# A change to a kernel

A Trainium2 kernel in raw Bass. Each change is traced through the code before it is run; then its result is given, and at the end why.

## The inputs

From the reference program:

~~~python
kernel_name = 'mk_adaln_ffn_d1_seqx_r8_fa4d2c'
_drawn_inputs = setup_inputs
def setup_inputs(seed: int=0):
    np.random.seed(seed)
    _w = jnp.asarray
    def _rec_inputs():
        import jax
        import jax.numpy as jnp
        _rk = jax.random.key(seed)
        x = -0.000125 + 0.9999 * jax.random.normal(jax.random.fold_in(_rk, 1), (128, 32, 512), jnp.float32)
        _lenS = 32 - jax.random.randint(jax.random.fold_in(_rk, 7), (128,), 0, max(1, 32 // 4) + 1, jnp.int32)
        _lenS2 = 32 - jax.random.randint(jax.random.fold_in(_rk, 8), (128,), 0, max(1, 32 // 4) + 1, jnp.int32)
        cond_128 = 0.0061147 + 1.02565 * jax.random.normal(jax.random.fold_in(_rk, 11), (128, 128), jnp.float32)
        fside_S_0 = -0.022604 + 0.987366 * jax.random.normal(jax.random.fold_in(_rk, 12), (32,), jnp.float32)
        return (x, cond_128, fside_S_0)
    x, cond_128, fside_S_0 = _rec_inputs()
    def _L0_cond_setup():
        import jax, jax.numpy as jnp
        import numpy as np
        from jax import lax
        N, C_IN, L = (32, 32, 512)
        C_OUT, K, GROUPS = (32, 9, 4)
        C_DIM, PAD, STRIDE = (128, 4, 1)
        key = jax.random.key(seed)
        k1, k2, k3, k4, k5 = jax.random.split(key, 5)
        x = jax.random.normal(k1, (N, C_IN, L), dtype=jnp.float32)
        c = jax.random.normal(k2, (N, C_DIM), dtype=jnp.float32)
        weight = jax.random.normal(k3, (C_OUT, C_IN // GROUPS, K), dtype=jnp.float32)
        c_weight = jax.random.normal(k4, (C_OUT, C_DIM), dtype=jnp.float32)
        bias = jax.random.normal(k5, (C_OUT,), dtype=jnp.float32)
        return {'x': x, 'c': c, 'weight': weight, 'c_weight': c_weight, 'bias': bias}
    _L0_cond_all = _L0_cond_setup()
    _L0_cond_in = {k: v for k, v in _L0_cond_all.items() if k in ('weight', 'c_weight')}
    del _L0_cond_all
    def _L0_ffn_setup():
        import jax, jax.numpy as jnp
        import numpy as np
        D = 512
        F = 1376
        B, S = (4, 256)
        key = jax.random.key(seed)
        k_x, k_g, k_u, k_d = jax.random.split(key, 4)
        scale = 0.02
        return {'x': jax.random.normal(k_x, (B, S, D), dtype=jnp.float32), 'W_gate': jax.random.normal(k_g, (F, D), dtype=jnp.float32) * scale, 'W_up': jax.random.normal(k_u, (F, D), dtype=jnp.float32) * scale, 'W_down': jax.random.normal(k_d, (D, F), dtype=jnp.float32) * scale}
    _L0_ffn_all = _L0_ffn_setup()
    _L0_ffn_in = {k: v for k, v in _L0_ffn_all.items() if k in ('W_gate', 'W_up', 'W_down')}
    del _L0_ffn_all
    return {'x': x, 'cond_128': cond_128, 'fside_S_0': fside_S_0, 'L0_cond_weight': _L0_cond_in['weight'], 'L0_cond_c_weight': _L0_cond_in['c_weight'], 'L0_ffn_W_gate': _L0_ffn_in['W_gate'], 'L0_ffn_W_up': _L0_ffn_in['W_up'], 'L0_ffn_W_down': _L0_ffn_in['W_down']}
def setup_inputs(seed=0):
    import zlib
    import numpy as np
    out = dict(_drawn_inputs(seed))
    spreads = {}
    factors = {}
    for name, (base, spread) in spreads.items():
        noise = np.random.default_rng([zlib.crc32(name.encode()), seed]).standard_normal(out[name].shape)
        drawn = base * np.exp(spread * noise) if base else spread * noise
        out[name] = jnp.asarray(drawn.astype(out[name].dtype))
    for name, factor in factors.items():
        out[name] = (out[name] * factor).astype(out[name].dtype)
    return out
~~~

## The kernel

This version passes the check below. Parts that the changes do not touch are left out, as marked.

~~~python
from contextlib import ExitStack
import concourse.bass as bass
from concourse import mybir
F32 = mybir.dt.float32
F32R = mybir.dt.float32r
BF16 = mybir.dt.bfloat16
ALU = mybir.AluOpType
ACT = mybir.ActivationFunctionType
P = 128
def adaln_ffn(nc, x, cond, bias, conv_w, ctx_w, w_gate, w_up, w_down, out):
    N, CH, L = x.shape
    _, CG, TAPS = conv_w.shape
    F = w_gate.shape[0]
    G = CH // CG
    PAD = TAPS // 2
    R = P // CG
    KC = L // P
    JJ = P // R
    WB = 4
    STEPS = L // R // WB
    TOK = WB * P
    OB = TOK // N
# ... lines 23 to 25 left out
    HALO = TAPS - 1
    QN = HALO + R
    TB0 = (R - HALO) * CG
    ROW = L + PAD
    CPG = STEPS + 1
    LD = 16
# ... lines 32 to 35 left out
    KINDS = 7
    RAW_A1, RAW_A2, K_S2, K_S1, K_S3, RAW_B2, K_S4 = range(KINDS)
# ... lines 38 to 48 left out
    NG = 3
# ... lines 50 to 73 left out
    with ExitStack() as ctx:
        def sb(name, shape, dt=F32, stack=ctx):
            return stack.enter_context(nc.sbuf_tensor(name, shape, dt))
        def sem(name):
            return ctx.enter_context(nc.semaphore(name))
        saved = nc.dram_tensor("saved", [SAVED, P, TOK], F32, kind="Internal").ap()
        g_all = sb("g_all", [P, FC, 2, TOK])
        hc_hi = sb("hc_hi", [P, KINDS, 2, TOK], F32R)
        hc_lo = sb("hc_lo", [P, KINDS, 2, TOK], F32R)
# ... lines 83 to 87 left out
        g_hi = sb("g_hi", [P, NG, TOK], F32R)
        g_lo = sb("g_lo", [P, NG, TOK], F32R)
        stage = sb("stage", [P, 2, KC, TOK])
        mix = sb("mix", [P, 6, TOK])
        w_nat = sb("w_nat", [P, NNAT, ROW])
        xt_hi = sb("xt_hi", [P, (2 * WB + 1) * P], F32R)
        xt_lo = sb("xt_lo", [P, (2 * WB + 1) * P], F32R)
        x_in = sb("x_in", [P, CG, P])
        x_blk = sb("x_blk", [P, WB, R, CG])
# ... lines 97 to 103 stand in the diff
        tb_hi = sb("tb_hi", [P, P], F32R)
        tb_lo = sb("tb_lo", [P, P], F32R)
        ident = sb("ident", [P, P])
# ... lines 107 to 109 left out
        x_first = g_all[:, 0:KC - 1, :, :].rearrange("p i a t -> p i (a t)").rearrange("p i (c l) -> p i c l", c=CG)
        win_first = g_all[:, 3:3 + KC, :, :].rearrange("p i a t -> p i (a t)").rearrange("p i (w n) -> p i w n", w=JJ)
        s_first = {K_S1: g_all[:, 7, :, :], K_S2: g_all[:, 8, :, :], K_S3: g_all[:, 9, :, :], K_S4: g_all[:, 10, :, :]}
        blk_first = copy0.rearrange("n (b r c) -> n b r c", b=WB, r=R)
        res = g_all[:, 8:10, :, :].rearrange("p a b t -> p (a b) t")
        ctx_w_rep = res[:, 0, :].rearrange("d (g p o) -> d g p o", g=G, p=R)
        cond_nat = res[:, 1, 0:P]
        cond_t = res[:, 1, P:2 * P]
        ctx_w_nat = res[0:CH, 1, 256:384]
# ... lines 119 to 124 stand in the diff
        banks = [ctx.enter_context(nc.psum_tensor(f"bank{n}", [P, TOK], F32)) for n in range(8)]
        chain_ps = (banks[0], banks[1])
        second_ps, third_ps = banks[2], banks[3]
        xt_ps, conv_ps, gate_ps, up_ps = banks[4:8]
        setup_a, setup_b = banks[1], banks[2]
        def acc(half, tt):
            return banks[4 + tt] if half == 0 else banks[tt]
# ... lines 132 to 138 stand in the diff
        ctx_mm = sem("ctx_mm")
        toep_mm = sem("toep_mm")
        bias_loaded = sem("bias_loaded")
        ctx_done = sem("ctx_done")
        toep_done = sem("toep_done")
# ... lines 144 to 149 stand in the diff
        t_done = [sem(f"t{i + 1}_done") for i in range(4)]
        w_hi_done = sem("w_hi_done")
        w_made = [sem(f"w_made{k}") for k in range(KINDS)]
# ... lines 153 to 160 left out
        x_blocked = sem("x_blocked")
# ... lines 162 to 166 left out
        conv_done = sem("conv_done")
        conv_out = sem("conv_out")
        staged = [[sem(f"staged{half}_{i}") for i in range(KC)] for half in range(2)]
        s_done = {k: sem(f"s_done{k}") for k in (K_S1, K_S2, K_S3, K_S4)}
# ... lines 171 to 202 left out
        def slot_w(s, part, q, w):
            at = (2 * part + q) * P
# ... lines 205 to 216 left out
            return x_first[:, i - 1] if grp == 0 and i > 0 else x_in[:]
        def blocks(grp, k):
            return blk_first if grp == 0 and k % 2 == 1 else x_blk
# ... lines 220 to 226 stand in the diff
            return third_ps if grp == 0 and k % 2 == 0 else conv_ps
        def windows(grp, i):
            return win_first[:, i] if grp == 0 else win
        def terms(w_hi, w_lo, v_hi, v_lo):
            return ((w_hi, v_hi), (w_lo, v_hi), (w_hi, v_lo))
        def ahead(g, m):
            steps = (("split", RAW_A1), ("split", RAW_A2), ("split", RAW_B2), ("sum", K_S1), ("split", K_S1), ("sum", K_S3),
                     ("split", K_S3), ("sum", K_S2), ("split", K_S2), ("sum", K_S4), ("split", K_S4))
# ... lines 235 to 238 left out
        def _(sp):
            def load_x(grp, i):
                sp.dma_start(x_place(grp, i), x[:, grp * CG:(grp + 1) * CG, i * P:(i + 1) * P]
                             ).then_inc(x_first_loaded[i] if grp == 0 else x_loaded, LD)
            def load_nat(f):
                w = width(f)
                for kind in range(2):
                    if 2 * f + kind >= NNAT:
                        sp.wait_ge(permuted[kind], f - NNAT // 2 + 1)
                    sp.dma_start(w_nat[0:w, (2 * f + kind) % NNAT, 0:L], (w_gate, w_up)[kind][f * P:f * P + w, :]
                                 ).then_inc(nat_loaded[(2 * f + kind) % NNAT], LD)
            def load_down(f):
                w = width(f)
                if f >= NDOWN:
                    sp.wait_ge(down_turned, f - NDOWN + 1)
# ... lines 254 to 267 left out
            def refill(s):
# ... lines 269 to 278 left out
                sp.dma_start(ring[:, new % NS, :].bitcast(F32), saved[saved_index(new)]).then_inc(slot_loaded[new % NS], LD)
            def stage_chunk(grp, i, channels=range(CG)):
                sp.wait_ge(conv_out, CPG * grp + 2 * i + 3)
                for o in channels:
                    sp.dma_start(stage[:, o // OB, i, (o % OB) * P:(o % OB + 1) * P],
                                 windows(grp, i)[o:P:CG, :, :]).then_inc(staged[o // OB][i], LD)
            def load_res(g, tt):
                sp.wait_ge(g_lo_done, UNITS * g + units(g).index((tt, 0)) + 1)
                sp.dma_start(res_at(tt), x[:, g * 2 * OB + tt, :]).then_inc(res_loaded[tt], LD)
            def store_y(g, half):
                for tt in range(half * OB, (half + 1) * OB):
                    sp.wait_ge(y_added, 2 * OB * g + tt + 1)
                    sp.dma_start(out[:, g * 2 * OB + tt, :], res_at(tt)).then_inc(y_stored[tt], LD)
            def stored(g):
                for tt in range(2 * OB):
                    sp.wait_ge(y_stored[tt], LD * (g + 1))
            sp.dma_start(conv_w_nat, conv_w.rearrange("o c k -> o (c k)")).then_inc(small_in, LD)
            sp.dma_start(ctx_w_nat, ctx_w).then_inc(small_in, LD)
            sp.dma_start(cond_nat, cond).then_inc(small_in, LD)
# ... lines 298 to 302 left out
            load_nat(1)
            stage_chunk(0, 0)
            stage_chunk(0, 1, range(OB))
# ... lines 306 to 312 stand in the diff
            for g in range(G):
                if g > 0:
                    refill(product_at(g, 0, 0))
                for f in range(FC):
# ... lines 317 to 321 left out
                    if g == 0 and f + 4 < FC:
                        load_nat(f + 4)
# ... lines 324 to 330 stand in the diff
                            sp.wait_ge(hc_done[kind], hc_count(g))
                    if g + 1 < G and f % 2 == 0 and 2 <= f <= 8:
                        stage_chunk(g + 1, f // 2 - 1)
# ... lines 334 to 340 stand in the diff
                        load_down(f + NDOWN)
                    if g == 0 and half == 0 and f + 1 < FC:
# ... lines 343 to 345 left out
                    if g == 0 or half == 1:
                        for part in range(2):
                            refill(down_at(g, f, half, part))
# ... lines 349 to 353 left out
            for tt in range(2 * OB):
                sp.wait_ge(y_stored[tt], LD * G)
        @block.gpsimd
        def _(pool):
            pool.memset(ident[:], 0.0).then_inc(consts, 1)
# ... lines 359 to 365 stand in the diff
            pool.affine_select(out=sel, in_=sel, compare_op=ALU.not_equal, fill=1.0, base=0,
                               pattern=[[-1, TAPS], [-TAPS, CG]], channel_multiplier=1).then_inc(consts, 1)
            def block_x(grp, k):
                if grp == 0:
                    pool.wait_ge(x_first_loaded[k // 2], LD)
                else:
# ... lines 372 to 380 stand in the diff
                w = width(f)
                for kind in range(2):
                    slot = (2 * f + kind) % NNAT
                    pool.wait_ge(nat_loaded[slot], LD * ((2 * f + kind) // NNAT + 1))
# ... lines 385 to 388 left out
                    pool.tensor_copy(perm[0:w, kind, :].rearrange("f (i p j) -> f i p j", i=KC, p=R),
                                     w_nat[0:w, slot, PAD:ROW].rearrange("f (i j p) -> f i p j", i=KC, p=R)
                                     ).then_inc(permuted[kind], 1)
            def mix_t(f):
                w = width(f)
                if f > 0:
                    pool.wait_ge(w_made[K_S3], f)
                    pool.wait_ge(w_made[RAW_B2], f)
                pool.wait_ge(t_done[T2], f + 1)
                pool.tensor_tensor(t_all[:, T3, :, 0:w], t_all[:, T2, :, 0:w], x_gate[:, 0:2, 0:w], ALU.subtract).then_inc(t_done[T3], 1)
                pool.tensor_tensor(t_all[:, T4, :, 0:w], x_gate[:, 2:4, 0:w], t_all[:, T2, :, 0:w], ALU.subtract).then_inc(t_done[T4], 1)
            def mix_t_lo(f):
                w = width(f)
                for kind in (K_S3, RAW_B2):
                    s = product_at(0, f, kind)
                    pool.wait_ge(w_hi_done, w_hi_count(f, kind))
                    pool.tensor_tensor(slot_half(s, 1, w), t_all[:, T_OF[kind], :, 0:w], slot_half(s, 0, w).bitcast(F32),
                                       ALU.subtract).then_inc(w_made[kind], 1)
            def mix_h_first(q):
# ... lines 408 to 413 stand in the diff
            permute(0)
            block_x(0, 4)
# ... lines 416 to 420 left out
            mix_h_first(0)
            mix_t_lo(0)
            mix_h_first(1)
            for g in range(G):
                for f in range(FC):
                    if g + 1 < G and f == 0:
# ... lines 427 to 432 left out
                    if g + 1 < G and f + 1 < STEPS:
                        block_x(g + 1, f + 1)
# ... lines 435 to 450 stand in the diff
                for q in range(QN):
                    bank, at = (setup_a, setup_b)[q // (QN // 2)], (q % (QN // 2)) * CH
                    first = QN - 1 - q
                    for n in range(3):
                        mm = pe.matmul(bank[:, at:at + CH], select[:, first:first + R, :], conv_w_t[:, n, :],
# ... lines 456 to 462 stand in the diff
                elif grp == 0 and k > 1:
                    pe.wait_ge(xt_lo_done, k - 1)
                elif grp > 0:
                    pe.wait_ge(xt_lo_done, STEPS * grp + k)
                if k == 0 and grp >= 2:
                    pe.wait_ge(y_added, 2 * OB * (grp - 1))
                for b in range(WB):
                    mm = pe.transpose(xt_bank(grp, k)[:, b * P:(b + 1) * P], blocks(grp, k)[:, b, :, :], ident[:])
                mm.then_inc(x_turned, 1)
# ... lines 472 to 495 stand in the diff
                w = width(f)
                pe.wait_ge(permuted[0], f + 1)
                if f > 0:
                    pe.wait_ge(gate_kept, f)
                for i in range(KC):
                    mm = pe.transpose(gate_ps[:, i * P:i * P + w], perm[0:w, 0, i * P:(i + 1) * P], ident[0:w, 0:w])
                mm.then_inc(gate_turned, 1)
# ... lines 503 to 508 stand in the diff
                    mm = pe.transpose(up_ps[:, i * P:i * P + w], perm[0:w, 1, i * P:(i + 1) * P], ident[0:w, 0:w])
                mm.then_inc(up_turned, 1)
            def down_bank(f):
                return gate_ps if f == 0 else (second_ps, chain_ps[1])[f % 2]
            def turn_down(f):
                w = width(f)
                pe.wait_ge(down_loaded[f % NDOWN], LD * (f // NDOWN + 1))
# ... lines 516 to 523 left out
                for q in range(KC):
                    mm = pe.transpose(down_bank(f)[0:w, q * P:(q + 1) * P], down_nat(f)[:, q, 0:w], ident[:])
                mm.then_inc(down_turned, 1)
            def product(g, f, kind):
                n, w, s = FC * g + f, width(f), product_at(g, f, kind)
                bank = (chain_ps[f % 2], second_ps, chain_ps[f % 2], third_ps, chain_ps[f % 2], chain_ps[f % 2], third_ps)[kind]
                if g == 0:
                    pe.wait_ge(w_made[kind], f + 1)
                else:
                    pe.wait_ge(slot_loaded[s % NS], LD * loads_in_slot(s))
                if kind == 0:
                    if f > 1:
                        pe.wait_ge(silu_b_done, n - 1)
# ... lines 537 to 550 stand in the diff
                    if f > 0:
                        pe.wait_ge(up_a_done, n)
                    elif g > 0:
                        pe.wait_ge(y_added, 2 * OB * g)
                    else:
                        pe.wait_ge(conv_out, CPG)
                elif kind == 4:
                    pe.wait_ge(copied2, n + 1)
                elif kind == 5:
# ... lines 560 to 563 left out
                for q in range(2):
                    if f == 0:
                        pe.wait_ge(hc_done[kind], hc_count(g, q))
                    for t, (wt, hv) in enumerate(terms(slot_w(s, 0, q, w), slot_w(s, 1, q, w), hc_hi[:, kind, q, :], hc_lo[:, kind, q, :])):
                        mm = pe.matmul(bank[0:w, :], wt, hv, start=fresh and q == 0 and t == 0, stop=q == 1 and t == 2,
                                       skip_group_check=not fresh)
                mm.then_inc(product_done[kind], 1)
            def down(g, m):
# ... lines 572 to 576 left out
                else:
                    for part in range(2):
                        s = down_at(g, f, half, part)
                        pe.wait_ge(slot_loaded[s % NS], LD * loads_in_slot(s))
                if f == 0 and half == 0:
# ... lines 582 to 585 left out
                    if g + 1 < G:
                        pe.wait_ge(conv_out, CPG * (g + 2))
                        pe.wait_ge(xt_lo_done, STEPS * (g + 2))
# ... lines 589 to 593 left out
                wd_hi, wd_lo = (ring[0:w, down_at(g, f, half, part) % NS, :] for part in range(2))
                for tt in range(OB):
                    at = slice(tt * P, (tt + 1) * P)
                    hi, lo = g_hi[0:w, u % NG, at], g_lo[0:w, u % NG, at]
                    for t, (gs, wd) in enumerate(((hi, wd_hi), (hi, wd_lo), (lo, wd_hi))):
                        mm = pe.matmul(acc(half, tt)[:], gs, wd, start=f == 0 and t == 0, stop=f == FC - 1 and t == 2)
                    if f == FC - 1 and tt < OB - 1:
# ... lines 601 to 618 stand in the diff
            turn_up(1)
            for g in range(G):
                conv = g + 1 < G
                product(g, 0, 0)
                for f in range(FC):
                    product(g, f, 1)
                    if conv and f == 1:
                        conv_head(g + 1)
                    if conv and f < STEPS:
# ... lines 628 to 652 left out
        def _(act):
            def hi(dst, src):
# ... lines 655 to 674 stand in the diff
                if s >= NS:
                    used, count = last_use(s - NS)
                    act.wait_ge(used, count)
                    act.wait_ge(slot_stored[s % NS], LD * made_in_slot(s - NS))
            def w_raw(f, kind, src):
                s = product_at(0, f, kind)
                take_slot(s)
                hi(slot_half(s, 0, width(f)), src).then_inc(w_hi_done, 1)
            def w_mixed(f, kind):
# ... lines 684 to 686 left out
                hi(slot_half(s, 0, width(f)), t_all[:, T_OF[kind], :, 0:width(f)]).then_inc(w_hi_done, 1)
            def prepare(f, part):
                w = width(f)
                if part == 0:
                    act.wait_ge(gate_turned, f + 1)
                    if f > 0:
                        act.wait_ge(t_done[T1], f)
                        act.wait_ge(t_done[T4], f)
                    hi(x_gate[:, :, 0:w], gate_ps[:].rearrange("p (i f) -> p i f", i=KC)[:, :, 0:w]).then_inc(gate_kept, 1)
                    act.wait_ge(gate_kept, f + 1)
                    w_raw(f, RAW_A1, x_gate[:, 0:2, 0:w])
                    w_raw(f, RAW_A2, x_gate[:, 2:4, 0:w])
                elif part == 1:
                    act.wait_ge(up_turned, f + 1)
                    w_raw(f, K_S4, up_ps[:].rearrange("p (i f) -> p i f", i=KC)[:, 2:4, 0:w])
                elif part == 2:
                    w_mixed(f, K_S1)
                    w_mixed(f, K_S2)
                else:
                    w_mixed(f, K_S3)
                    w_mixed(f, RAW_B2)
            def split_down(f):
# ... lines 709 to 712 left out
                bank = gate_ps if f == 0 else (second_ps, chain_ps[1])[f % 2]
                hi(ring[0:w, down_at(0, f, 0, 0) % NS, :], bank[0:w, :]).then_inc(down_hi_done, 1)
            def split_h(g, kind, q):
                src, dst = hc_source(g, kind)[:, q, :], hc_hi[:, kind, q, :]
                if kind in s_done:
                    act.wait_ge(s_done[kind], hc_count(g, q))
                else:
                    half, i = {RAW_A1: (0, 0), RAW_A2: (0, 2), RAW_B2: (1, 2)}[kind]
# ... lines 721 to 726 stand in the diff
                                    4: (product_done[4], copy4, copied4)}[kind]
                act.wait_ge(done, n + 1)
                if n > 0 and kind == 0:
                    act.wait_ge(gate_a_done, n)
                elif n > 0 and kind == 2:
                    act.wait_ge(g_done[0], n)
                elif n > 0:
                    act.wait_ge(g_done[1], n)
                w = width(f)
                hi(to[0:w], chain_ps[f % 2][0:w, :]).then_inc(copied, 1)
# ... lines 737 to 746 left out
            def split_g(g, m):
# ... lines 748 to 757 left out
                hi(g_hi[0:w, u % NG, :], g_all[0:w, f, half, :]).then_inc(g_hi_done, 1)
            def stage_second(i):
# ... lines 760 to 792 stand in the diff
                if g > 0:
                    copy_chain(FC * g, 0, 0)
                for f in range(FC):
# ... lines 796 to 802 stand in the diff
                    if conv and f < STEPS:
                        split_x(g + 1, f)
                    if last:
# ... lines 806 to 824 left out
                for m in range(2, UNITS):
# ... lines 826 to 829 left out
                    if step == "split":
                        split_h(g + 1, kind, 0)
                        split_h(g + 1, kind, 1)
        @block.vector
        def _(dve):
            def lo(dst, src, hi_part):
# ... lines 836 to 868 stand in the diff
                lo(tb_lo[:, TB0:P].rearrange("p (q o) -> p q o", o=CG), toep[:, grp, 0:HALO, :],
# ... lines 870 to 878 stand in the diff
                s, w = product_at(0, f, kind), width(f)
                dve.wait_ge(w_hi_done, w_hi_count(f, kind))
                lo(slot_half(s, 1, w), src, slot_half(s, 0, w)).then_inc(w_made[kind], 1)
            def prepare(f, part):
                w = width(f)
                up = up_ps[:].rearrange("p (i f) -> p i f", i=KC)
                if part == 0:
                    w_lo(f, RAW_A1, x_gate[:, 0:2, 0:w])
                    w_lo(f, RAW_A2, x_gate[:, 2:4, 0:w])
                elif part == 1:
                    w_lo(f, K_S4, up[:, 2:4, 0:w])
                    dve.tensor_tensor(t_all[:, T1, :, 0:w], up[:, 0:2, 0:w], x_gate[:, 0:2, 0:w], ALU.subtract).then_inc(t_done[T1], 1)
                    dve.wait_ge(t_done[T1], f + 1)
                    if f > 0:
                        dve.wait_ge(t_done[T4], f)
                    dve.tensor_tensor(t_all[:, T2, :, 0:w], up[:, 2:4, 0:w], t_all[:, T1, :, 0:w], ALU.subtract).then_inc(t_done[T2], 1)
                else:
                    w_lo(f, K_S1, t_all[:, T1, :, 0:w])
                    w_lo(f, K_S2, t_all[:, T2, :, 0:w])
            def split_down(f):
                w = width(f)
                dve.wait_ge(down_hi_done, f + 1)
                bank = gate_ps if f == 0 else (second_ps, chain_ps[1])[f % 2]
                lo(ring[0:w, down_at(0, f, 0, 1) % NS, :], bank[0:w, :], ring[0:w, down_at(0, f, 0, 0) % NS, :]).then_inc(down_made, 1)
            def read_head(grp):
                if grp == 0:
                    dve.wait_ge(ctx_done, 1)
                dve.wait_ge(conv_done, CPG * grp + 1)
                dve.tensor_tensor(head[HEAD0:P, :], conv_ps[HEAD0:P, 0:P], ctxb[HEAD0:P, grp, :],
                                  ALU.add).then_inc(conv_out, 1)
            def read_conv(grp, k):
# ... lines 910 to 919 left out
                last = dve.tensor_tensor(to[:, w0:w0 + n, :], conv_bank(grp, k)[:, 0:n * P].rearrange("p (w n) -> p w n", w=n),
                                         ctxb[:, grp:grp + 1, :].broadcast_to([P, n, P]), ALU.add)
                if k == STEPS - 1:
# ... lines 923 to 925 left out
                    last = dve.tensor_copy(to[HEAD0:P, JJ - 1, :], head[HEAD0:P, :])
                last.then_inc(conv_out, 1)
            def mix_h_first(kind, q):
                a1, a2, b1, b2 = (stage[:, half, i + q, :] for half in range(2) for i in (0, 2))
                s = {k: s_first[k][:, q, :] for k in s_first}
                if kind == K_S1:
                    dve.wait_ge(staged[1][q], LD * OB)
                    dve.wait_ge(staged[1][2 + q], LD * OB)
                    dve.tensor_tensor(s[K_S1], b1, b2, ALU.add).then_inc(s_done[K_S1], 1)
                elif kind == K_S2:
                    dve.wait_ge(staged[0][q], LD * OB)
                    dve.wait_ge(s_done[K_S1], q + 1)
                    dve.tensor_tensor(s[K_S2], s[K_S1], a1, ALU.subtract).then_inc(s_done[K_S2], 1)
                else:
                    dve.wait_ge(s_done[K_S2], q + 1)
                    dve.wait_ge(staged[0][2 + q], LD * OB)
                    dve.tensor_tensor(s[K_S4], a2, s[K_S2], ALU.subtract).then_inc(s_done[K_S4], 1)
# ... lines 943 to 960 left out
            def split_h(g, kind, q):
                dve.wait_ge(hc_hi_done[kind], hc_count(g, q))
                lo(hc_lo[:, kind, q, :], hc_source(g, kind)[:, q, :], hc_hi[:, kind, q, :]).then_inc(hc_done[kind], 1)
# ... lines 964 to 982 left out
            def up_a(n, f):
                dve.wait_ge(product_done[6], n + 1)
                w = width(f)
                dve.tensor_tensor(copy2[0:w], third_ps[0:w, :], copy2[0:w], ALU.add).then_inc(up_a_done, 1)
            def gated(n, f, half):
                w = width(f)
                if half == 0:
                    dve.wait_ge(up_a_done, n + 1)
                    dve.wait_ge(silu_a_done, n + 1)
                    if n >= FC and f < 2 * OB:
                        dve.wait_ge(y_stored[f], LD * (n // FC))
# ... lines 994 to 998 left out
            def split_g(g, m):
# ... lines 1000 to 1002 left out
                lo(g_lo[0:w, u % NG, :], g_all[0:w, f, half, :], g_hi[0:w, u % NG, :]).then_inc(g_lo_done, 1)
            def add_residual(g, half):
                for tt in range(OB):
                    at = half * OB + tt
                    dve.wait_ge(res_loaded[at], LD * (g + 1))
                    if tt < OB - 1:
                        dve.wait_ge(y_done, 2 * (OB - 1) * g + (OB - 1) * half + tt + 1)
# ... lines 1010 to 1044 stand in the diff
                    n = FC * g + f
                    more = g == 0 and f + 1 < FC
                    last = f == FC - 1
# ... lines 1048 to 1054 stand in the diff
                    if conv and f < STEPS:
                        split_x(g + 1, f)
                    if last:
# ... lines 1058 to 1061 left out
                    if last:
# ... lines 1063 to 1105 left out
~~~

## The check

Each version is built for the chip and then run in the instruction-level simulator with its race detector on. The run must end, and the outputs must be finite and agree with the reference within bounds. A version can fail by a data race, a semaphore race, a deadlock, NaN or inf, wrong values, a read of memory that it has not written, or a refusal by the build. The simulator fills memory that was never written with NaN and refuses most reads of bytes that still belong to an earlier tile.

## Change 1, to the kernel above

~~~diff
--- before.py
+++ after.py
@@ -97,7 +97,6 @@
         win = sb("win", [P, JJ, P])
         head = sb("head", [P, P])
         ctxb = sb("ctxb", [P, G, P])
-        bias_col = sb("bias_col", [P, G, 1])
         toep = sb("toep", [P, G, QN, CG])
         ta_hi = sb("ta_hi", [P, P], F32R)
         ta_lo = sb("ta_lo", [P, P], F32R)
@@ -119,6 +118,9 @@
         conv_w_t = res[0:CG * TAPS, 1, 384:384 + 3 * CH // 2].bitcast(BF16).rearrange("k (a o) -> k a o", a=3)
         conv_w_nat = res[0:CH, 1, 432:432 + CG * TAPS]
         conv_w_rest = res[0:CG * TAPS, 2, 160:160 + 2 * CH].rearrange("k (a o) -> k a o", a=2)
+        ones = res[0:1, 2, 256:256 + P]
+        bias_row = res[0:1, 2, 384:384 + G * CG]
+        bias_rep = res[0:1, 3, :].rearrange("a (g m) -> a g m", g=G)
         SEL_W = QN + R - 1
         select_f32 = res[0:CG * TAPS, 2, 0:CG * SEL_W // 2]
         select = select_f32.bitcast(BF16).rearrange("k (s c) -> k s c", c=CG)
@@ -132,7 +134,6 @@
         small_in = sem("small_in")
         consts = sem("consts")
         setup_t = sem("setup_t")
-        parts = sem("parts")
         ctx_w_ready = sem("ctx_w_ready")
         cond_ready = sem("cond_ready")
         conv_w_ready = sem("conv_w_ready")
@@ -144,6 +145,7 @@
         nat_loaded = [sem(f"nat_loaded{i}") for i in range(NNAT)]
         nat_wrapped = sem("nat_wrapped")
         permuted = [sem("gate_permuted"), sem("up_permuted")]
+        x_blocked_first = sem("x_blocked_first")
         gate_turned = sem("gate_turned")
         up_turned = sem("up_turned")
         gate_kept = sem("gate_kept")
@@ -220,7 +222,12 @@
         def copy_block(copy, grp, k):
             r0 = (k % 2) * WB * R
             copy(blocks(grp, k)[:, :, :, :], x_place(grp, k // 2)[:, :, r0:r0 + WB * R]
-                 .rearrange("n c (b r) -> n b r c", r=R)).then_inc(x_blocked, 1)
+                 .rearrange("n c (b r) -> n b r c", r=R)).then_inc(x_blocked_first if grp == 0 and k == 0 else x_blocked, 1)
+        def xt_at(grp, k):
+            return (k if grp == 0 else k % 2) * WB * P
+        xt_first = [part[:, K_S1:, :, :].rearrange("p k q t -> p (k q t)") for part in (hc_hi, hc_lo)]
+        def xt(grp):
+            return xt_first if grp == 0 else (xt_hi[:], xt_lo[:])
         def xt_bank(grp, k):
             return chain_ps[0] if grp == 0 and k % 2 == 1 else xt_ps
         def conv_bank(grp, k):
@@ -306,7 +313,8 @@
             stage_chunk(0, 2, range(OB))
             load_nat(2)
             stage_chunk(0, 3, range(OB))
-            sp.wait_ge(x_blocked, 2)
+            sp.wait_ge(x_blocked, 1)
+            sp.wait_ge(x_blocked_first, 1)
             load_x(1, 0)
             save_products(0)
             load_nat(3)
@@ -324,7 +332,7 @@
                     for fk in phase1[7 * f + 1:7 * f + 8]:
                         refill(product_at(g, *fk))
                     if g + 1 < G and f % 2 == 0 and f // 2 + 1 < KC:
-                        sp.wait_ge(x_blocked, STEPS * (g + 1) + f + 2)
+                        sp.wait_ge(x_blocked, STEPS * (g + 1) + f + 1)
                         load_x(g + 1, f // 2 + 1)
                     if g + 1 < G and f == 2:
                         for kind in range(KINDS):
@@ -334,7 +342,7 @@
                 if g == 0:
                     save_down(0)
                 if g + 2 < G:
-                    sp.wait_ge(x_blocked, STEPS * (g + 2))
+                    sp.wait_ge(x_blocked, STEPS * (g + 2) - 1)
                     load_x(g + 2, 0)
                 for m, (f, half) in enumerate(units(g)):
                     if g == 0 and half == 0 and f + NDOWN < FC:
@@ -359,7 +367,8 @@
             pool.memset(select_f32, 0.0).then_inc(consts, 1)
             pool.memset(tb_hi[:, 0:TB0].bitcast(F32), 0.0).then_inc(consts, 1)
             pool.memset(tb_lo[:, 0:TB0].bitcast(F32), 0.0).then_inc(consts, 1)
-            pool.wait_ge(consts, 4)
+            pool.memset(ones, 1.0).then_inc(consts, 1)
+            pool.wait_ge(consts, 5)
             pool.affine_select(out=ident[:], in_=ident[:], compare_op=ALU.not_equal, fill=1.0, base=0,
                                pattern=[[-1, P]], channel_multiplier=1).then_inc(consts, 1)
             sel = select[:, R - 1:R - 1 + TAPS, :]
@@ -372,9 +381,7 @@
                     pool.wait_ge(x_loaded, LD * (KC * (grp - 1) + k // 2 + 1))
                 if grp > 0:
                     pool.wait_ge(x_turned, STEPS * grp + k)
-                elif k == 1:
-                    pool.wait_ge(x_blocked, 1)
-                else:
+                elif k > 1:
                     pool.wait_ge(x_turned, k - 1)
                 copy_block(pool.tensor_copy, grp, k)
             def permute(f):
@@ -408,6 +415,9 @@
                 for half in range(2):
                     pool.wait_ge(staged[half][q], LD * OB)
                 pool.tensor_tensor(s_first[K_S3][:, q, :], stage[:, 0, q, :], stage[:, 1, q, :], ALU.subtract).then_inc(s_done[K_S3], 1)
+            pool.wait_ge(bias_loaded, LD)
+            pool.tensor_copy(bias_rep.rearrange("a g (r o) -> a g r o", r=R),
+                             bias_row.rearrange("a (g r o) -> a g r o", g=G, r=1).broadcast_to([1, G, R, CG])).then_inc(consts, 1)
             block_x(0, 1)
             block_x(0, 2)
             block_x(0, 3)
@@ -435,16 +445,19 @@
         @block.tensor
         def _(pe):
             def setup_transposes():
-                pe.wait_ge(consts, 6)
+                pe.wait_ge(consts, 7)
                 pe.wait_ge(small_in, 3 * LD)
                 pe.transpose(xt_ps[0:CG * TAPS, 0:CH], conv_w_nat, ident[0:CH, 0:CH])
-                pe.transpose(xt_ps[:, P:P + CH], ctx_w_nat, ident[0:CH, 0:CH])
+                pe.transpose(up_ps[:, 0:CH], ctx_w_nat, ident[0:CH, 0:CH])
                 pe.transpose(setup_a[:, 0:P], cond_nat, ident[:]).then_inc(setup_t, 1)
             def ctx_products():
                 pe.wait_ge(ctx_w_ready, 1)
                 pe.wait_ge(cond_ready, 1)
+                pe.wait_ge(consts, 8)
                 for g in range(G):
-                    mm = pe.matmul(conv_ps[:, g * P:(g + 1) * P], ctx_w_rep[:, g, :, :], cond_t, start=True, stop=True)
+                    at = slice(g * P, (g + 1) * P)
+                    pe.matmul(up_ps[:, at], ctx_w_rep[:, g, :, :], cond_t, start=True, stop=False)
+                    mm = pe.matmul(up_ps[:, at], bias_rep[:, g, :], ones, start=False, stop=True)
                 mm.then_inc(ctx_mm, 1)
             def toep_products():
                 pe.wait_ge(conv_w_ready, 1)
@@ -456,7 +469,10 @@
                                        start=n == 0, stop=n == 2)
                 mm.then_inc(toep_mm, 1)
             def turn_x(grp, k):
-                pe.wait_ge(x_blocked, STEPS * grp + k + 1)
+                if grp == 0 and k == 0:
+                    pe.wait_ge(x_blocked_first, 1)
+                else:
+                    pe.wait_ge(x_blocked, STEPS * grp + k)
                 if grp == 0 and k == 0:
                     pe.wait_ge(conv_w_ready, 1)
                     pe.wait_ge(cond_ready, 1)
@@ -472,24 +488,22 @@
             def conv_head(grp):
                 pe.wait_ge(t_lo_done, grp + 1)
                 pe.wait_ge(xt_lo_done, STEPS * grp + 1)
-                if grp == 0:
-                    pe.wait_ge(ctx_done, 1)
-                else:
+                if grp > 0:
                     pe.wait_ge(conv_out, CPG * grp)
-                for n, (t, v) in enumerate(terms(tb_hi, tb_lo, xt_hi, xt_lo)):
+                for n, (t, v) in enumerate(terms(tb_hi, tb_lo, *xt(grp))):
                     mm = pe.matmul(conv_ps[:, 0:P], t[:], v[:, 0:P], start=n == 0, stop=n == 2)
                 mm.then_inc(conv_done, 1)
             def conv_step(grp, k):
                 bank = conv_bank(grp, k)
                 if grp > 0 or k > 0:
                     pe.wait_ge(conv_out, CPG * grp + k + (grp > 0))
-                at = (k % 2) * WB * P
-                for n, (t, v) in enumerate(terms(ta_hi, ta_lo, xt_hi, xt_lo)):
+                at = xt_at(grp, k)
+                for n, (t, v) in enumerate(terms(ta_hi, ta_lo, *xt(grp))):
                     pe.matmul(bank[:], t[:], v[:, at:at + WB * P], start=n == 0, stop=False)
                 cols = (WB if k < STEPS - 1 else WB - 1) * P
                 pe.wait_ge(xt_hi_done, STEPS * grp + min(k + 2, STEPS))
                 pe.wait_ge(xt_lo_done, STEPS * grp + min(k + 2, STEPS))
-                for n, (t, v) in enumerate(terms(tb_hi, tb_lo, xt_hi, xt_lo)):
+                for n, (t, v) in enumerate(terms(tb_hi, tb_lo, *xt(grp))):
                     mm = pe.matmul(bank[:, 0:cols], t[:], v[:, at + P:at + P + cols], start=False, stop=n == 2)
                 mm.then_inc(conv_done, 1)
             def turn_gate(f):
@@ -503,6 +517,8 @@
             def turn_up(f):
                 w = width(f)
                 pe.wait_ge(permuted[1], f + 1)
+                if f == 0:
+                    pe.wait_ge(ctx_done, 1)
                 if f > 0:
                     pe.wait_ge(t_done[T2], f)
                 for i in range(KC):
@@ -537,14 +553,14 @@
                     elif g > 0:
                         pe.wait_ge(y_added, 2 * OB * (g - 1) + OB + f + 1)
                     elif f == 1:
-                        pe.wait_ge(toep_done, 1)
+                        pe.wait_ge(toep_done, 2)
                 elif kind == 1:
                     if f > 0:
                         pe.wait_ge(gate_a_done, n)
                     elif g > 0:
                         pe.wait_ge(y_added, 2 * OB * (g - 1) + OB + 3)
                     else:
-                        pe.wait_ge(toep_done, 1)
+                        pe.wait_ge(toep_done, 2)
                 elif kind == 2:
                     pe.wait_ge(copied0, n + 1)
                 elif kind == 3:
@@ -601,18 +617,18 @@
                         mm.then_inc(y_done, 1)
                 mm.then_inc(down_done, 1)
             setup_transposes()
+            toep_products()
+            turn_x(0, 0)
+            turn_x(0, 1)
             ctx_products()
-            turn_x(0, 0)
-            toep_products()
-            turn_x(0, 1)
+            turn_x(0, 2)
+            conv_head(0)
             for k in range(STEPS):
-                if k == 0:
-                    conv_head(0)
-                if k + 2 < STEPS:
-                    turn_x(0, k + 2)
+                if k + 3 < STEPS:
+                    turn_x(0, k + 3)
+                if k == 2:
+                    turn_gate(0)
                 if k == 3:
-                    turn_gate(0)
-                if k == 4:
                     turn_up(0)
                 conv_step(0, k)
             turn_gate(1)
@@ -655,20 +671,18 @@
                 return act.activation(dst, src, ACT.Copy)
             def split_toep(grp):
                 if grp == 0:
-                    act.wait_ge(toep_done, 1)
+                    act.wait_ge(toep_done, 2)
                 else:
                     act.wait_ge(conv_done, CPG * grp)
                 hi(ta_hi[:], toep[:, grp:grp + 1, HALO:QN, :])
                 hi(tb_hi[:, TB0:P], toep[:, grp:grp + 1, 0:HALO, :]).then_inc(t_hi_done, 1)
             def split_x(grp, k):
-                if k >= 2:
-                    act.wait_ge(conv_done, CPG * grp + k)
-                elif grp > 0:
-                    act.wait_ge(conv_done, CPG * grp)
+                if grp > 0:
+                    act.wait_ge(conv_done, CPG * grp + (k if k >= 2 else 0))
                 act.wait_ge(x_turned, STEPS * grp + k + 1)
-                at = (k % 2) * WB * P
-                last = hi(xt_hi[:, at:at + WB * P], xt_bank(grp, k)[:])
-                if k % 2 == 0 and k > 0:
+                at = xt_at(grp, k)
+                last = hi(xt(grp)[0][:, at:at + WB * P], xt_bank(grp, k)[:])
+                if grp > 0 and k % 2 == 0 and k > 0:
                     last = hi(xt_hi[:, 2 * WB * P:], xt_bank(grp, k)[:, 0:P])
                 last.then_inc(xt_hi_done, 1)
             def take_slot(s):
@@ -721,6 +735,8 @@
                     act.wait_ge(staged[half][i + q], LD * OB * (g + 1))
                 if g > 0:
                     act.wait_ge(product_done[kind], FC * g)
+                elif kind >= K_S1:
+                    act.wait_ge(conv_done, CPG)
                 hi(dst, src).then_inc(hc_hi_done[kind], 1)
             def copy_chain(n, f, kind):
                 done, to, copied = {0: (product_done[0], copy0, copied0), 2: (product_done[2], copy2, copied2),
@@ -760,33 +776,40 @@
                 act.wait_ge(conv_out, 2 * i + 3)
                 for o in range(OB, CG):
                     act.dma_start(stage[:, 1, i, (o - OB) * P:(o - OB + 1) * P], win_first[o:P:CG, i, :, :]).then_inc(staged[1][i], LD)
-            for g in range(G):
-                act.dma_start(bias_col[:, g, :], bias[g * CG:(g + 1) * CG].rearrange("(a o b) -> a o b", a=1, b=1)
-                              .broadcast_to([R, CG, 1])).then_inc(bias_loaded, LD)
-            act.wait_ge(consts, 6)
+            act.dma_start(bias_row, bias.rearrange("(a o) -> a o", a=1)).then_inc(bias_loaded, LD)
+            act.wait_ge(consts, 7)
             act.activation(head[0:1, 0:1], ident[0:1, 0:1], ACT.Sigmoid)
             act.wait_ge(setup_t, 1)
             hi(cond_t, setup_a[:, 0:P]).then_inc(cond_ready, 1)
             act.wait_ge(x_first_loaded[0], LD)
             copy_block(hi, 0, 0)
+            act.wait_ge(toep_mm, 1)
+            hi(toep[:, :, 0:QN // 2, :], setup_a[:, 0:QN // 2 * CH].rearrange("p (q g o) -> p g q o", g=G, o=CG)).then_inc(toep_done, 1)
+            split_toep(0)
             split_x(0, 0)
-            split_toep(0)
+            split_x(0, 1)
+            act.wait_ge(ctx_mm, 1)
+            hi(ctxb[:], up_ps[:].rearrange("p (g n) -> p g n", g=G)).then_inc(ctx_done, 1)
             for k in range(STEPS):
-                if k < STEPS - 1:
-                    split_x(0, k + 1)
-                if 3 <= k <= 6:
-                    prepare(0, k - 3)
+                if k + 2 < STEPS:
+                    split_x(0, k + 2)
+                if 2 <= k <= 5:
+                    prepare(0, k - 2)
                 if k in (4, 6):
                     stage_second(k // 2 - 1)
-            split_h(0, RAW_A1, 0)
-            split_h(0, RAW_A1, 1)
+                if k >= 6:
+                    split_h(0, RAW_A1, k - 6)
             stage_second(3)
+            for kind in (RAW_A2, K_S1, K_S2):
+                split_h(0, kind, 0)
             split_h(0, K_S3, 0)
             split_h(0, K_S3, 1)
             copy_chain(0, 0, 0)
-            for kind in (RAW_A2, K_S1, K_S2, RAW_B2, K_S4):
+            for kind in (RAW_A2, K_S1, K_S2):
+                split_h(0, kind, 1)
+            prepare(1, 0)
+            for kind in (RAW_B2, K_S4):
                 split_h(0, kind, 0)
-            for kind in (RAW_A2, K_S1, K_S2, RAW_B2, K_S4):
                 split_h(0, kind, 1)
             for g in range(G):
                 conv = g + 1 < G
@@ -796,7 +819,7 @@
                     n = FC * g + f
                     more = g == 0 and f + 1 < FC
                     last = f == FC - 1
-                    if more:
+                    if more and f > 0:
                         prepare(f + 1, 0)
                     if conv and f == 0:
                         split_toep(g + 1)
@@ -836,33 +859,27 @@
                 return dve.tensor_tensor(dst, src, hi_part.bitcast(F32), ALU.subtract)
             def copy_ctx_w():
                 dve.wait_ge(setup_t, 1)
-                dve.tensor_copy(ctx_w_rep, xt_ps[:, P:P + CH].rearrange("d (g a o) -> d g a o", g=G, a=1)
+                dve.tensor_copy(ctx_w_rep, up_ps[:, 0:CH].rearrange("d (g a o) -> d g a o", g=G, a=1)
                                 .broadcast_to([P, G, R, CG])).then_inc(ctx_w_ready, 1)
             def split_conv_w():
+                dve.wait_ge(setup_t, 1)
                 for n in range(3):
                     rest = xt_ps[0:CG * TAPS, 0:CH] if n == 0 else conv_w_rest[:, n - 1, :]
                     last = dve.tensor_copy(conv_w_t[:, n, :], rest)
                     if n < 2:
-                        last.then_inc(parts, 1)
-                        dve.wait_ge(parts, 2 * n + 1)
-                        dve.tensor_tensor(conv_w_rest[:, n, :], rest, conv_w_t[:, n, :], ALU.subtract).then_inc(parts, 1)
-                        dve.wait_ge(parts, 2 * n + 2)
+                        last.then_inc(setup_t, 1)
+                        dve.wait_ge(setup_t, 2 * n + 2)
+                        dve.tensor_tensor(conv_w_rest[:, n, :], rest, conv_w_t[:, n, :], ALU.subtract).then_inc(setup_t, 1)
+                        dve.wait_ge(setup_t, 2 * n + 3)
                 last.then_inc(conv_w_ready, 1)
-            def read_ctx():
-                dve.wait_ge(ctx_mm, 1)
-                dve.wait_ge(bias_loaded, LD * G)
-                dve.tensor_tensor(ctxb[:], conv_ps[:].rearrange("p (g n) -> p g n", g=G),
-                                  bias_col[:].broadcast_to([P, G, P]), ALU.add).then_inc(ctx_done, 1)
             def read_toep():
                 dve.wait_ge(toep_mm, 1)
-                for n, bank in enumerate((setup_a, setup_b)):
-                    q0 = n * (QN // 2)
-                    last = dve.tensor_copy(toep[:, :, q0:q0 + QN // 2, :],
-                                           bank[:, 0:QN // 2 * CH].rearrange("p (q g o) -> p g q o", g=G, o=CG))
-                last.then_inc(toep_done, 1)
+                q0 = QN // 2
+                dve.tensor_copy(toep[:, :, q0:QN, :], setup_b[:, 0:q0 * CH].rearrange("p (q g o) -> p g q o", g=G, o=CG)
+                                ).then_inc(toep_done, 1)
             def split_toep(grp):
                 if grp == 0:
-                    dve.wait_ge(toep_done, 1)
+                    dve.wait_ge(toep_done, 2)
                 dve.wait_ge(t_hi_done, grp + 1)
                 lo(ta_lo[:].rearrange("p (q o) -> p q o", o=CG), toep[:, grp, HALO:QN, :],
                    ta_hi[:].rearrange("p (q o) -> p q o", o=CG))
@@ -870,9 +887,9 @@
                    tb_hi[:, TB0:P].rearrange("p (q o) -> p q o", o=CG)).then_inc(t_lo_done, 1)
             def split_x(grp, k):
                 dve.wait_ge(xt_hi_done, STEPS * grp + k + 1)
-                at = (k % 2) * WB * P
-                last = lo(xt_lo[:, at:at + WB * P], xt_bank(grp, k)[:], xt_hi[:, at:at + WB * P])
-                if k % 2 == 0 and k > 0:
+                at = xt_at(grp, k)
+                last = lo(xt(grp)[1][:, at:at + WB * P], xt_bank(grp, k)[:], xt(grp)[0][:, at:at + WB * P])
+                if grp > 0 and k % 2 == 0 and k > 0:
                     last = lo(xt_lo[:, 2 * WB * P:], xt_bank(grp, k)[:, 0:P], xt_hi[:, 2 * WB * P:])
                 last.then_inc(xt_lo_done, 1)
             def w_lo(f, kind, src):
@@ -1010,35 +1027,38 @@
                     else:
                         dve.wait_ge(down_done, UNITS * g + units(g).index((FC - 1, half)) + 1)
                     dve.tensor_tensor(res_at(at), acc(half, tt)[:], res_at(at), ALU.add).then_inc(y_added, 1)
+            split_conv_w()
             copy_ctx_w()
-            split_conv_w()
+            read_toep()
+            split_toep(0)
             split_x(0, 0)
-            read_toep()
-            read_ctx()
-            split_toep(0)
+            split_x(0, 1)
+            read_head(0)
             for k in range(STEPS):
-                if k < STEPS - 1:
-                    split_x(0, k + 1)
-                if k == 0:
-                    read_head(0)
+                if k + 2 < STEPS:
+                    split_x(0, k + 2)
+                if 2 <= k <= 4:
+                    prepare(0, k - 2)
                 read_conv(0, k)
-                if 3 <= k <= 5:
-                    prepare(0, k - 3)
-            for kind in (RAW_A1, K_S3):
-                for q in range(2):
-                    split_h(0, kind, q)
-            for q in range(2):
-                if q == 1:
-                    split_h(0, RAW_A2, q)
-                mix_h_first(K_S1, q)
-                mix_h_first(K_S2, q)
-                if q == 0:
-                    split_h(0, RAW_A2, q)
-                split_h(0, K_S1, q)
-                split_h(0, K_S2, q)
-                mix_h_first(K_S4, q)
-                split_h(0, RAW_B2, q)
-                split_h(0, K_S4, q)
+                if k >= 6:
+                    split_h(0, RAW_A1, k - 6)
+            mix_h_first(K_S1, 0)
+            mix_h_first(K_S2, 0)
+            for kind in (RAW_A2, K_S1, K_S2):
+                split_h(0, kind, 0)
+            split_h(0, K_S3, 0)
+            split_h(0, K_S3, 1)
+            split_h(0, RAW_A2, 1)
+            mix_h_first(K_S1, 1)
+            mix_h_first(K_S2, 1)
+            split_h(0, K_S1, 1)
+            split_h(0, K_S2, 1)
+            prepare(1, 0)
+            mix_h_first(K_S4, 0)
+            mix_h_first(K_S4, 1)
+            for kind in (RAW_B2, K_S4):
+                split_h(0, kind, 0)
+                split_h(0, kind, 1)
             for g in range(G):
                 conv = g + 1 < G
                 for f in range(FC):
@@ -1048,7 +1068,7 @@
                     gate_a(n, f)
                     if conv and f == 1:
                         read_head(g + 1)
-                    if more:
+                    if more and f > 0:
                         prepare(f + 1, 0)
                     if conv and f == 0:
                         split_toep(g + 1)
~~~

### Trace

1. The hunks in order.
 - `bias_col` goes; `ones`, `bias_row` and `bias_rep` arrive in partition 0 of `res`.
 - Semaphore `parts` goes; `x_blocked_first` arrives.
 - `copy_block` selects its semaphore. `xt_at`, `xt_first` and `xt` place group 0's transposed x in kinds 3..6 of `hc_hi`/`hc_lo`.
 - The `sp` waits on `x_blocked` shift by one.
 - Pool gains a memset of `ones` and a `bias_rep` copy, and `block_x(0, 1)` loses its wait.
 - PE: `ctx_w_nat` is transposed into `up_ps` (bank 7), and the context products plus a K=1 bias matmul land there. `toep_products()` moves ahead of `ctx_products()` and `turn_x(0, 0)`. `turn_x`, the conv functions, `turn_up` and the `toep_done` thresholds change.
 - ACT: `split_toep`, `split_x` and `split_h` waits change, a single bias DMA replaces four, and ACT reads half of the Toeplitz result and writes `ctxb`.
 - DVE: `split_conv_w` counts on `setup_t`, `read_ctx` goes, `read_toep` reads only `setup_b`, and the startup order changes.

2. Sizes: CG=8, R=16, JJ=8, STEPS=8, TOK=512, QN=24, SEL_W=39, CPG=9. `select_f32` covers 0:156 of `res` row 2 and `conv_w_rest` covers 160:224. `ones` is 256:384 and `bias_row` is 384:416, so they are disjoint; `bias_rep` fills row 3 with 4*128=512. Every byte read by the bias matmul is written: the memset writes `ones`, and the copy writes `bias_rep` after `pool.wait_ge(bias_loaded, LD)`, one DMA of 16.

3. Do the `consts` counts agree? Five memsets give 5, two selects give 7, the bias copy gives 8. The PE waits for 7 at setup and 8 before the bias products; ACT waits for 7. Only Pool increments it, and no count is short.

4. Could later writers of `g_all[:, 8:10]` destroy these constants early? K_S3 goes to `g_all[:, 9]` on Pool after `pool.wait_ge(staged[half][q], LD * OB)`. Staging follows `conv_out`, which follows `read_head`'s `dve.wait_ge(ctx_done, 1)`, which follows `ctx_mm`. That chain closes it.

5. Block counting. Group 0's k=0 now counts on `x_blocked_first`, so block (grp, k) is count 8*grp+k of `x_blocked`: (0,1) is 1, (0,7) is 7, (1,0) is 8. `turn_x` waits for `STEPS * grp + k`, which matches. Block (0,1) writes `blk_first`, not `x_blk`, and block (0,0) no longer counts on `x_blocked`, so the dropped wait has neither a buffer nor the order of two increments left to guard. Block (0,2) rewrites `x_blk` after `x_turned` 1. The `sp` thresholds each drop by one, consistently.

6. The `xt_first` area has 4*2*512=4096 columns, equal to 8*512. Step 7 reads 3712:4096 with its 384 columns, so it stays inside. Could `split_h` overwrite it while the conv still reads? For kinds 3..6, `act.wait_ge(conv_done, CPG)` demands all nine conv results; DVE's low part waits for `hc_hi_done`. K_S2 is kind 2, outside the area. Ordered.

7. `setup_t` is now incremented by the PE and then DVE. DVE's first increment comes after `dve.wait_ge(setup_t, 1)`, so value 1 can only be the PE's. DVE then waits for 2, 3, 4, 5 after its own instructions in turn. No wait can be met by a wrong increment.

8. The moved `toep_products()`. Which waits does it now carry? `setup_transposes` ends with `pe.transpose(setup_a[:, 0:P], cond_nat, ident[:]).then_inc(setup_t, 1)`, so bank 1 columns 0:128 hold the transposed condition. ACT reads them: `act.wait_ge(setup_t, 1)`, then `hi(cond_t, setup_a[:, 0:P]).then_inc(cond_ready, 1)`. The next PE work is `toep_products`. Its only wait is `pe.wait_ge(conv_w_ready, 1)`, and the q loop follows directly. At q=0, `bank` is `setup_a` and `at` is 0, so the first matmul writes `setup_a[:, 0:32]`; q=0..3 cover columns 0:128, the bytes ACT reads.

9. Does `conv_w_ready` imply ACT's read? `split_conv_w` waits for `setup_t` 1, then only for its own `setup_t` increments at 2 to 5, and then increments `conv_w_ready`. Nothing there waits for ACT. The earlier PE waits, `consts` 7 and `small_in` 48, precede the transpose. The former order ran `ctx_products` and `turn_x(0, 0)` first, and each waits for `cond_ready`. Both now come after the Toeplitz matmuls, so the ordering has gone.

10. Could timing serve as order? After `setup_t` ACT has one 128-column copy, while DVE has five small operations, so ACT probably reads first in time. That is no dependency: ACT could still be held by `consts` or its Sigmoid activation's table load. The Trainium skill's PSUM page says that PSUM must be guarded with semaphores by bank and quadrant, and that a matmul against a ScalarE read there collides without any arbitration. Here even the columns coincide. This is an unordered write after read between PE and ACT.

11. Remaining places. `up_ps`: `ctx_products` waits for `ctx_w_ready`, so DVE has read the transpose; `turn_up(0)` waits for `ctx_done`. Each g's start=True pass is followed immediately by its bias pass, so clearing bits in the bank loses no open sum. Toeplitz results are split by bank, ACT on bank 1 and DVE on bank 2, each after `toep_mm`, and users wait for `toep_done` 2.

12. Is there a startup cycle? Toeplitz needs DVE alone; ACT's `split_x(0, 0)` needs `turn_x(0, 0)`; ACT's `ctx_mm` follows `turn_x(0, 1)`, which needs Pool's block 1; `turn_x(0, 2)` needs `xt_lo_done` 1. At k=2 ACT's `split_x(0, 4)` needs `x_turned` 5, which the PE reaches before k=2. No cycle appears in the printed startup lines.

13. Weighing. The arithmetic, space and counts hold. The one fault is the lost `cond_ready` order between ACT's read of `setup_a[:, 0:P]` and the PE's Toeplitz writes to it, met at the very start. Values would probably survive the likely timing, but a race detector that follows semaphores should report it. The forecast is a data race on PSUM bank 1.

Verdict before the run: it fails with a data race (chance of passing: 8 in 100).

### Result

The version failed with a data race.

~~~text
PsumBankConflict: PSUM bank conflict (core 0): PE WRITE(bank1) and the earlier Activation READ(bank1) both use PSUM bank 1, partitions 0-31, and nothing orders them: the earlier instruction is Activation instruction #3 and engine PE is only synchronized with Activation instructions through #0.
Prior Instruction I-6361 : ACT Activation wait:S[setup_t]>=1 out=[dt.float32@g_all_set+8832:[[11264, 128], [1, 128]]] in=[dt.float32@bank1_set:[[512, 128], [1, 128]], 0, 1, 0] func=ActivationFunctionType.Copy  update:S[cond_ready]++1
Current Instruction I-1724 :  PE Matmult wait:S[conv_w_ready]>=1 out=[dt.float32@bank1_set:[[512, 128], [1, 32]]] in=[dt.bfloat16@g_all_set+18176:[[22528, 72], [1, 32]], dt.bfloat16@g_all_set+18616:[[22528, 72], [1, 128]]] start_tensor_calc=True stop_tensor_calc=False tile_size=(128, 128) tile_position=(0, 0) 
~~~

## Trying a fix

Steps 8 to 10 found it: I-6361 is ACT's copy of `setup_a[:, 0:P]`, I-1724 the q=0 Toeplitz matmul writing 32 columns of bank 1 on `conv_w_ready` alone. Moving `toep_products()` first lost `cond_ready`. A repair must restore that wait there, covering every Toeplitz write and keeping the new order.

~~~diff
--- before.py
+++ after.py
@@ -461,4 +461,5 @@
                 mm.then_inc(ctx_mm, 1)
             def toep_products():
+                pe.wait_ge(cond_ready, 1)
                 pe.wait_ge(conv_w_ready, 1)
                 for q in range(QN):
~~~

`cond_ready` rises when ACT's copy completes, so every Toeplitz write into bank 1 now follows that read. ACT needs only `consts` 7 and `setup_t` 1 before it, neither of which depends on the Toeplitz products, so no cycle arises. No count or space changes. The remaining risk is a second fault behind this one: the K=1 bias matmul, the reused `hc_hi` and `hc_lo` area, or a wait in left-out lines. The printed orders appear closed. Chance of passing: 83 in 100.

The patched version passed the check.

The run confirms that the wait orders every Toeplitz write behind ACT's read and that no second fault shows in the simulator; the patched version was not run on a chip. The patch cures the fault. It gives up only the Toeplitz products' overlap with that copy. "must restore that wait there" is too strong: `split_conv_w` could instead wait for `cond_ready` before raising `conv_w_ready`.

## Why change 1 failed

The deciding rule is the Trainium skill's PSUM page: a TensorE write and a ScalarE read of one bank and quadrant must be ordered by semaphore. A chip that overlapped them would raise `PSUM_COLLISION`, and the read would mostly return wrong data; whether these two would overlap is not run. In the kernel before the change, `ctx_products()` and `turn_x(0, 0)` came first on the PE, and both wait for `cond_ready`.

The trace in hindsight. The forecast before the first run was right. Steps 8 and 9 decided it: `toep_products` waits only for `conv_w_ready`, and "Nothing there waits for ACT".

Recounted without change: 24 Toeplitz steps, `consts` at 8, `xt_first` at 4096 columns, last slice 3712 to 4096. One clause of step 10 is false: `consts` cannot still hold ACT once `setup_t` is raised, because the PE itself waits for `consts` 7 before the transpose that raises it.

Step 10's view that ACT "probably reads first in time" is a guess about the chip. The message calls the ACT read the earlier instruction, which is the simulator's order and no dependency. Step 12 covers printed startup lines alone. The patched version keeps the changes judged sound in steps 3 to 7 and 11, and its pass settles those doubts for the simulator.

To carry over. When work is moved earlier on an engine's queue, list the waits in the instructions it now precedes, and check that its own waits, with those still ahead of it on that queue, cover every other engine's earlier read or write of the PSUM bank and quadrants it writes.
